# A change to a kernel

A Trainium2 kernel in raw Bass. Each change is traced through the code before it is run; then its result is given, and at the end why.

## The inputs

The reference program's inputs, by name, type and shape:

~~~text
x: float32 [16, 256, 512]
ctx_1024: float32 [16, 256, 512]
mask_Bx1x1xS2_if1: int32 [16, 1, 1, 256]
mask_BxS2_bk0: bool [16, 256]
L0_xattn_Wv: float32 [512, 512]
L0_xattn_bv: float32 [512]
L0_xattn_Wk: float32 [512, 512]
L0_xattn_bk: float32 [512]
L0_xattn_Wq: float32 [512, 512]
L0_xattn_bq: float32 [512]
L0_xattn_Wo: float32 [512, 512]
L0_xattn_bo: float32 [512]
L0_ffn_w_gate: float32 [2048, 512]
L0_ffn_w_up: float32 [2048, 512]
L0_ffn_w_down: float32 [512, 2048]
L1_xattn_ln_g: float32 [512]
L1_xattn_ln_b: float32 [512]
L1_xattn_Wq: float32 [512, 512]
L1_xattn_Wkv: float32 [512, 1024]
L1_xattn_Wo: float32 [512, 512]
L1_ffn_w_gate: float32 [8, 512]
L1_ffn_w1: float32 [8, 512, 256]
L1_ffn_w2: float32 [8, 256, 512]
L1_ffn_w3: float32 [8, 512, 256]
L1_ffn_sw1: float32 [512, 512]
L1_ffn_sw2: float32 [512, 512]
L1_ffn_sw3: float32 [512, 512]
L1_ffn_expert_bias: float32 [8]
~~~

## The kernel

This version passes the check below. Parts that the changes do not touch are left out, as marked.

~~~python
import concourse.bass as bass
from concourse import mybir
from contextlib import ExitStack
import math
F32 = mybir.dt.float32
F32R = mybir.dt.float32r
BF16 = mybir.dt.bfloat16
U32 = mybir.dt.uint32
ALU = mybir.AluOpType
ACT = mybir.ActivationFunctionType
AX = mybir.AxisListType
P = 128
BATCH, SEQ, DIM = 16, 256, 512
TOK = BATCH * SEQ
KC = DIM // P
QT = SEQ // P
# ... lines 17 to 23 left out
def wait_apart(engine, semaphore, count):
    if not isinstance(count, int) or count > 0:
        engine.wait_ge(semaphore, count)
        engine.nop(nofuse=True)
class Element:
    def __init__(self, index, parity, count, group=2):
        self.index, self.par, self.count, self.group = index + parity // group, parity % group, count, group
        self.n = group * self.index + self.par
    def plus(self, k):
        return Element(self.index, self.par + k, self.count, self.group)
    def has(self, k):
        return not isinstance(self.n, int) or self.n + k < self.count
    def dma(self):
        return self.index * 16 + 16
def run_elements(engine, count, iteration, ahead=2, group=2):
    for par in range(group):
        iteration(Element(0, par, count, group))
    with engine.Fori(1, (count - ahead) // group) as index:
        for par in range(group):
# ... lines 43 to 47 left out
    at = 0
# ... lines 49 to 53 left out
        at = end
def rows_of(t, el, tiles=QT):
    return t[bass.ts(el.n, tiles * P), :].rearrange("(t p) d -> p t d", p=P)
KB = 1024
# ... lines 58 to 90 left out
def attention_phase(nc, ctx, banks, tag, heads, x_in, ctx_in, mask_in, mask_value, x_out, w_views, q_bias, k_bias,
# ... lines 92 to 95 left out
    pairs = heads // 2
    QUADS = heads // 4
# ... lines 98 to 100 left out
    def sb(name, at, shape, dt=F32):
        return nc.alloc_sbuf_tensor_at(f"{tag}_{name}", shape, dt, offset=SB_BASE + at)
    smalls = [places["smalls"] * KB]
    def small(name, shape, dt=F32):
        at = smalls[0]
        smalls[0] += (math.prod(shape[1:]) * 4 + 31) // 32 * 32
        return sb(name, at, shape, dt)
    sems = []
    def sem(name):
        sems.append(ctx.enter_context(nc.semaphore(f"{tag}_{name}")))
        return sems[-1]
    def placed(name, shape, dt=F32):
        return sb(name, places[name] * KB, shape, dt)
    wv, wk, wq, wo = [placed(w, [P, 2, KC, DIM], F32R) for w in ("wv", "wk", "wq", "wo")]
# ... lines 115 to 120 left out
    xn = placed("xn", [P, QT, DIM])
# ... lines 122 to 125 left out
    OT_SETS = 1 if QUADS == 4 else 2
# ... lines 127 to 130 left out
    ident = small("ident", [P, P])
    cols = small("cols", [P, 6, KC])
    BQ, BK, BV, GAIN, LBIAS = range(5)
# ... lines 134 to 150 left out
    WEIGHTS = {"Wv": (MADE.index("Wv"), view_v, stage_v, wv), "Wk": (MADE.index("Wk"), view_k, stage_k, wk),
               "Wq": (MADE.index("Wq"), view_q, stage_q, wq), "Wo": (MADE.index("Wo"), view_o, stage_o, wo)}
    s_bank, x_bank, pt_bank, o_bank = banks[0:4], banks[4:6], banks[6], banks[7]
# ... lines 154 to 179 left out
    ALL, SPLIT = "tvkqo", "tkq"
# ... lines 181 to 189 left out
    def quads_left(el, q):
        return (el.n - batches) * QUADS + q if isinstance(el.n, int) and el.n >= batches - 2 else None
# ... lines 192 to 214 left out
        bias = {"q": BQ, "k": BK}[u[0]]
# ... lines 216 to 220 left out
    last = Element(0, batches - 1, batches)
    gone = {"x": (xn_ready, batches * QT), "context": (x_done, units.count(ALL, "tc1", last)),
            "xn": (x_done, units.count(ALL, "tx1", last)), "wv": (x_done, units.count(ALL, "v1", last)),
            "wk": (x_done, units.count(ALL, "k1", last)), "wq": (x_done, units.count(ALL, "q1", last)),
            "even q, k": (s_done, (batches - 1) * QUADS * S_SETS), "odd q, k": (s_done, batches * QUADS * S_SETS),
            "scores": (ttr_done, batches * heads * QT), "probs": (pt_done, batches * heads),
            "pT": (pv_done, batches * GROUPS), "o_bank": (otlo_done, batches * GROUPS),
            "values": (v_done, batches * QT), "work banks": (out_done, (batches - 1) * QT),
            "first scores bank": (out_done, batches * QT - 1), "all": (out_done, batches * QT)}
    made = {"rows": stored}
    def load_weight(sp, name, half=None):
        n, view, stage, _ = WEIGHTS[name]
# ... lines 233 to 247 left out
        for par in range(2):
# ... lines 249 to 272 left out
    def sync(sp, beside=None):
# ... lines 274 to 319 left out
        for par in range(2):
# ... lines 321 to 325 left out
        nc.gpsimd.affine_select(out=ident[:], in_=ident[:], compare_op=ALU.not_equal, fill=1.0, base=0,
                                pattern=[[-1, P]], channel_multiplier=1).then_inc(consts_ready, 1)
        pool.wait_ge(consts_ready, 2)
    LN_STEPS = 9 if normed_twice else 4
    def normalise(pool, el):
        step = [0]
        def chained(ins):
            step[0] += 1
            ins.then_inc(ln_step, 1)
            wait_apart(pool, ln_step, el.n * LN_STEPS + step[0])
        pool.wait_ge(stats_ready, el.n + 1)
        if not isinstance(el.n, int) or el.n > 0:
            wait_apart(pool, x_done, units.count(ALL, "tx1", el.plus(-1)))
        mean, var = mv[:, :, 0], mv[:, :, 1]
        chained(nc.gpsimd.tensor_scalar(ln[:, 0], var, 1.0, EPS, ALU.mult, ALU.add))
        chained(nc.gpsimd.tensor_tensor(ln[:, 1], ln[:, 0], neg_half[:], ALU.pow))
        r = ln[:, 1]
        if normed_twice:
            chained(nc.gpsimd.tensor_tensor(ln[:, 2], var, r, ALU.mult))
            chained(nc.gpsimd.tensor_tensor(ln[:, 0], ln[:, 2], r, ALU.mult))
            chained(nc.gpsimd.tensor_scalar(ln[:, 2], ln[:, 0], 1.0, EPS, ALU.mult, ALU.add))
            chained(nc.gpsimd.tensor_tensor(ln[:, 3], ln[:, 2], neg_half[:], ALU.pow))
            chained(nc.gpsimd.tensor_tensor(ln[:, 1], r, ln[:, 3], ALU.mult))
        chained(nc.gpsimd.tensor_tensor(ln[:, 4], mean, r, ALU.mult))
        chained(nc.gpsimd.tensor_scalar(ln[:, 5], ln[:, 4], -1.0, 0.0, ALU.mult, ALU.add))
        for t in range(QT):
            nc.gpsimd.tensor_scalar(xn[:, t], xbuf[el.par][:, t], r[:, t:t + 1], ln[:, 5, t:t + 1],
                                    ALU.mult, ALU.add).then_inc(xn_ready, 1)
# ... lines 354 to 359 left out
    def gpsimd(pool, beside=None):
# ... lines 361 to 406 left out
        n, _, stage, w = WEIGHTS[name]
# ... lines 408 to 419 left out
        src = bank_of(el, u)
# ... lines 421 to 440 left out
        n, _, stage, _ = WEIGHTS["Wq"]
# ... lines 442 to 457 left out
    def scalar(act, beside=None):
# ... lines 459 to 552 left out
    def lo_of_weight(dve, name, piece=None):
        n, _, stage, w = WEIGHTS[name]
# ... lines 555 to 557 left out
        last = nc.vector.tensor_tensor(lo[:, cut], stage[:, cut], hi[:, cut].bitcast(F32), ALU.subtract)
# ... lines 559 to 586 left out
    def lo_of(dve, el, u):
# ... lines 588 to 594 left out
        src = bank_of(el, u)
        if u[0] == "t":
            dst = {"c": cT, "x": xnT}[u[1]]
# ... lines 598 to 601 left out
        dst = {"q": qT, "k": kT}[u[0]]
        fs, bias = feature_rows(u)
# ... lines 604 to 607 left out
        else:
            for m, f in enumerate(fs):
                last = nc.vector.scalar_tensor_tensor(
# ... lines 611 to 623 left out
    def vector(dve, beside=None):
# ... lines 625 to 760 left out
        def iteration(el):
            for q in range(QUADS):
                (quad_of_16 if QUADS == 4 else quad_of_8)(el, q)
                if beside:
                    beside.vector_sums(dve, el, q)
                if beside and quads_left(el, q):
                    beside.vector_beside(dve, quads_left(el, q))
# ... lines 768 to 774 stand in the diff
    def query_bias(pe):
        n, _, stage, _ = WEIGHTS["Wq"]
# ... lines 777 to 784 left out
    def bank_free(pe, el, u):
        if u in BEHIND and last_batch(el):
            if u == "o0":
                pe.wait_ge(ttr_done, batches * heads * QT)
            else:
                pe.wait_ge(even_out, batches * pairs)
                pe.wait_ge(odd_out, batches * pairs)
            return
        v, ve = units.before_in_bank(u, el)
        if v is None:
            if prior:
                pe.wait_ge(*prior.gone["gate bank" if u == "tc0" else "up bank"])
# ... lines 797 to 803 left out
    def use(pe, el, u):
# ... lines 805 to 808 left out
        dst, t = bank_of(el, u), int(u[-1])
        if u[0] == "t":
            if u[1] == "x":
                pe.wait_ge(xn_ready, el.n * QT + t + 1)
                src = xn[:, t]
            else:
                pe.wait_ge(c_loaded[el.par], el.dma())
                src = cbuf[el.par][:, t]
            for k in range(KC):
                last = nc.tensor.transpose(dst[:, k * P:(k + 1) * P], src[:, k * P:(k + 1) * P], ident[:])
        elif u[0] in "vo":
            if u[0] == "v":
                pe.wait_ge(lo_done, units.count(SPLIT, f"tc{t}", el))
            src, w = (cT, wv) if u[0] == "v" else (oT[el.par % OT_SETS], wo)
# ... lines 823 to 829 left out
        else:
            w, src, need = (wq, xnT, "tx1") if u[0] == "q" else (wk, cT, "tc1")
# ... lines 832 to 843 left out
    def tensor_beside(pe, tile):
        if tile == 8:
            query_bias(pe)
# ... lines 847 to 852 left out
    def tensor(pe, beside=None):
# ... lines 854 to 858 left out
        def scores(el, q):
# ... lines 860 to 911 left out
        def iteration(el):
            for q in range(QUADS):
                ne, nq = next_quad(el, q)
                for j in range(4):
# ... lines 916 to 921 left out
                    if j == 0 and beside and QUADS == 4 and quads_left(el, q):
                        beside.tensor_totals_read(pe, quads_left(el, q))
# ... lines 924 to 926 left out
                            probs_v(ge, g)
# ... lines 928 to 939 stand in the diff
    phase = Phase(sync, gpsimd, scalar, vector, tensor, sems)
    phase.gone, phase.made = gone, made
    phase.sync_beside, phase.sync_between, phase.sync_behind = sync_beside, sync_between, sync_behind
    phase.gpsimd_beside = gpsimd_beside
    phase.scalar_beside, phase.scalar_units, phase.vector_beside = scalar_beside, scalar_units, vector_beside
    phase.vector_units = vector_units
    phase.tensor_beside, phase.tensor_units = tensor_beside, tensor_units
    return phase
def ternary_ffn_phase(nc, ctx, banks, tag, x_in, x_out, w_gate, w_up, w_down, prior, tiles=TOK // P):
    inner = w_gate.shape[0]
    NC = inner // DIM
    IK = inner // P
    WN = inner * DIM // P
    MAGIC = 1.5 * 2.0 ** 23
    QMAX = 127.0
    SLICES = 4
    PIECES = 16
    SN = WN // SLICES
    def sb(name, at, shape, dt=F32):
        return nc.alloc_sbuf_tensor_at(f"{tag}_{name}", shape, dt, offset=SB_BASE + at)
    sems = []
    def sem(name):
        sems.append(ctx.enter_context(nc.semaphore(f"{tag}_{name}")))
        return sems[-1]
    smalls = [195 * KB]
    def small(name, shape, dt=F32):
        at = smalls[0]
        smalls[0] += (math.prod(shape[1:]) * (4 if dt == F32 else 2) + 31) // 32 * 32
# ... lines 968 to 976 stand in the diff
    wd = sb("wd", 116 * KB, [P, IK, DIM], BF16)
    at = iter((0, 4, 12, 28, 44, 52, 60))
    resb = sb("resb", next(at) * KB, [P, 2, DIM])
    gate = sb("gate", next(at) * KB, [P, 4, DIM])
    hid = sb("hid", next(at) * KB, [P, 2, inner])
    hround = sb("hround", next(at) * KB, [P, 2, inner])
    hq = sb("hq", next(at) * KB, [P, 2, inner], BF16)
    hqT = sb("hqT", next(at) * KB, [P, 2, IK, P], BF16)
    xqT = sb("xqT", next(at) * KB, [P, 2, KC, P], BF16)
    part = sb("part", smalls[0], [P, 3, DIM])
# ... lines 987 to 993 stand in the diff
    winv = small("winv", [P, 3])
# ... lines 995 to 999 left out
    xmax = small("xmax", [P, 2, 3])
    xs = small("xs", [P, 2, 2])
# ... lines 1002 to 1024 stand in the diff
    (const_ready, x_loaded0, x_loaded1, r_loaded0, r_loaded1, stored0, stored1, bn_done, stats_ready, ln_step,
     xn_ready, xmax_ready, xmax_step, xs_ready, x_round, xq_ready, tx_out0, tx_out1, th_out00, th_out01, th_out10, th_out11,
     g_done, silu_done, u_done,
     h_done, hmax_step, hpart_ready, hs_ready, hmax_ready, h_round, hq_ready, d_done, out_done) = [sem(n) for n in (
# ... lines 1029 to 1032 left out
    tx_out, th_out = (tx_out0, tx_out1), ((th_out00, th_out01), (th_out10, th_out11))
    x_loaded, r_loaded, stored = (x_loaded0, x_loaded1), (r_loaded0, r_loaded1), (stored0, stored1)
    first = [Element(0, n, tiles) for n in range(4)]
    def rows(t, el):
# ... lines 1037 to 1041 left out
    def load_x(sp, el):
        src = rows(x_in, el)
        wait_apart(sp, xn_ready, el.n - 1)
        sp.dma_start(xbuf[:, el.par], src).then_inc(x_loaded[el.par], 16)
    def load_slice(sp, n, c):
# ... lines 1047 to 1052 stand in the diff
        return [2 * el.n, 2 * el.n + 1] if el.n < 2 else [el.n + 2] if el.n + 2 < PIECES else []
    def sync_sums(sp, el):
        for i in pieces_of(el):
            wait_apart(sp, w_abs, i)
            for n, w in enumerate((w_gate, w_up, w_down.rearrange("r (h c) -> (r h) c", c=DIM))):
                sp.dma_start(part[:, n], w[bass.ts(i, P), :]).then_inc(s_loaded, 16)
    def sync_first(sp):
        sp.wait_ge(*prior.gone["x"])
        load_slice(sp, 0, 0)
# ... lines 1062 to 1067 stand in the diff
        sp.wait_ge(*prior.gone["wv"])
        load_slice(sp, 1, 0)
        load_slice(sp, 1, 1)
# ... lines 1071 to 1087 stand in the diff
    def each_tile(iteration):
        for n in range(tiles):
            iteration(Element(n // 2, n % 2, tiles))
    def half_of_tile(half):
        return slice(half * HK * P, (half + 1) * HK * P)
    def number(el):
        return el.n if isinstance(el.n, int) else None
    def sync(sp, beside=None):
        def load_res(el):
# ... lines 1097 to 1106 stand in the diff
            sp.dma_start_transpose(hqT[:, el.par, half * HK:(half + 1) * HK],
                                   hq[:, el.par, half_of_tile(half)]).then_inc(th_out[half][el.par], 16)
# ... lines 1109 to 1118 stand in the diff
            if el.has(4):
                load_x(sp, el.plus(4))
            turn_h(el, 0)
            if el.has(1):
# ... lines 1123 to 1129 stand in the diff
            wait_apart(sp, out_done, el.n + 1)
            sp.dma_start(dst, resb[:, el.par]).then_inc(stored[el.par], 16)
        each_tile(iteration)
        if beside:
            beside.sync_behind(sp)
# ... lines 1135 to 1146 stand in the diff
        wait_apart(pool, w_loaded[n][c], 16)
        nc.gpsimd.tensor_scalar(raw[n][c][:], raw[n][c][:], winv[:, n:n + 1], MAGIC, ALU.mult, ALU.add) \
            .then_inc(w_rounded, 1)
    def normalise(pool, el):
        def chained(k, ins):
            ins.then_inc(ln_step, 1)
            wait_apart(pool, ln_step, el.n * 4 + k)
        wait_apart(pool, stats_ready, el.n + 1)
        l, m = ln[:, el.par], mv[:, el.par]
        chained(1, nc.gpsimd.tensor_scalar(l[:, 0:1], m[:, 1:2], 1.0, EPS, ALU.mult, ALU.add))
        chained(2, nc.gpsimd.tensor_tensor(l[:, 1:2], l[:, 0:1], neg_half[:], ALU.pow))
        chained(3, nc.gpsimd.tensor_tensor(l[:, 2:3], m[:, 0:1], l[:, 1:2], ALU.mult))
        chained(4, nc.gpsimd.tensor_scalar(l[:, 3:4], l[:, 2:3], -1.0, 0.0, ALU.mult, ALU.add))
        wait_apart(pool, xmax_ready, el.n - 1)
        nc.gpsimd.tensor_scalar(xn[:, el.par], xbuf[:, el.par], l[:, 1:2], l[:, 3:4],
                                ALU.mult, ALU.add).then_inc(xn_ready, 1)
    def gpsimd_beside(pool, step):
# ... lines 1164 to 1166 left out
            rounded(pool, 0, 1)
        elif step in (-9, -8):
# ... lines 1169 to 1190 stand in the diff
                cut = half_of_tile(half)
                if not isinstance(el.n, int) or el.n > 1:
# ... lines 1193 to 1207 stand in the diff
                beside.gpsimd_beside(pool, el.n)
            if el.has(1):
                round_h(el.plus(1))
        each_tile(iteration)
# ... lines 1212 to 1221 stand in the diff
        elif quad == -4:
            integer(act, 0, 2)
            integer(act, 0, 3)
        elif quad in (-3, -2):
# ... lines 1226 to 1229 left out
    def scalar(act, beside=None):
        act.wait_ge(*prior.gone["scores"])
        integer(act, 2, 0)
        integer(act, 2, 1)
        def silus(el, cs):
            for c in cs:
                act.wait_ge(g_done, el.n * NC + c + 1)
                wait_for(act, h_done, (el.n - 1) * NC + c + 1)
# ... lines 1238 to 1264 left out
    def vector_sums(dve, el, quad):
        pieces = pieces_of(el)
        for i in pieces[:1] if quad == 2 else pieces[1:] if quad == 3 else []:
            dve.wait_ge(s_loaded, i * 48 + 48)
            nc.vector.tensor_reduce(wsum[:, :, bass.ds(i, 1)], part[:], AX.X, ALU.add, apply_absolute_value=True) \
                .then_inc(w_abs, 1)
    def vector_scales(dve, quad):
        if quad == -8:
            dve.wait_ge(w_abs, PIECES)
            nc.vector.reduce_sum(wpart[:], wsum[:], AX.X).then_inc(w_part, 1)
        elif quad == -7:
            dve.wait_ge(w_total, 1)
            nc.vector.tensor_scalar(wmean[:], sum_bank[:, 0:3], 1.0 / (inner * DIM), None, ALU.mult).then_inc(w_scale, 1)
            dve.wait_ge(w_scale, 1)
# ... lines 1279 to 1288 stand in the diff
        nc.vector.bn_stats(stats[:, el.par], xbuf[:, el.par]).then_inc(bn_done, 1)
        wait_apart(dve, bn_done, el.n + 1)
        nc.vector.bn_aggr(mv[:, el.par], stats[:, el.par]).then_inc(stats_ready, 1)
    def x_scale(dve, el):
        dve.wait_ge(xn_ready, el.n + 1)
        wait_for(dve, x_round, el.n - 1)
        nc.vector.tensor_reduce(xmax[:, el.par, 0:1], xn[:, el.par], AX.X, ALU.max,
                                apply_absolute_value=True).then_inc(xmax_ready, 1)
        wait_apart(dve, xmax_ready, el.n + 1)
        quant_scales(dve, el, xmax[:, el.par], xmax_step)
        wait_for(dve, silu_done, (el.n - 1) * NC)
        for n in range(2):
# ... lines 1301 to 1322 stand in the diff
            dve.wait_ge(xs_ready, (el.n + 1) * 2)
            def largest(c):
                dve.wait_ge(h_done, el.n * NC + c + 1)
                nc.vector.tensor_reduce(hpart[:, el.par, c:c + 1], hid[:, el.par, c * DIM:(c + 1) * DIM], AX.X,
                                        ALU.max, apply_absolute_value=True).then_inc(hpart_ready, 1)
            for c in range(NC):
                dve.wait_ge(u_done, el.n * NC + c + 1)
                dve.wait_ge(silu_done, el.n * NC + c + 1)
                nc.vector.scalar_tensor_tensor(hid[:, el.par, c * DIM:(c + 1) * DIM], u_bank[c % 2][:],
                                               xs[:, el.par, 1:2], gate[:, c % 4], ALU.mult, ALU.mult) \
                    .then_inc(h_done, 1)
                if steady and c == 0 and el.has(1):
# ... lines 1335 to 1342 stand in the diff
            wait_apart(dve, hmax_ready, el.n + 1)
# ... lines 1344 to 1346 left out
        def rows_out(el):
            dve.wait_ge(r_loaded[el.par], el.dma())
            dve.wait_ge(hs_ready, el.n + 1)
# ... lines 1350 to 1358 stand in the diff
        def iteration(el):
            if el.has(1):
                hidden(el.plus(1))
            if beside and el.n == tiles - 1:
                beside.vector_units(dve)
            rows_out(el)
            if el.has(4):
                row_stats(dve, el.plus(4))
# ... lines 1367 to 1407 stand in the diff
                        last = nc.tensor.matmul(bank[c % 2][:], xqT[:, el.par, k], w[:, k, c * DIM:(c + 1) * DIM],
                                                start=(k == 0), stop=(k == KC - 1))
                    last.then_inc(done, 1)
        def down(el, beside):
# ... lines 1412 to 1439 stand in the diff
    phase.gone, phase.made = gone, made
# ... lines 1441 to 1449 stand in the diff
    EXPERTS, HID = w1.shape[0], w1.shape[2]
# ... lines 1451 to 1453 left out
    TILES = 4
    WIDE = TILES * P
# ... lines 1456 to 1458 left out
    def sb(name, at, shape, dt=F32):
        return nc.alloc_sbuf_tensor_at(f"{tag}_{name}", shape, dt, offset=SB_BASE + at)
    sems = []
    def sem(name):
        sems.append(ctx.enter_context(nc.semaphore(f"{tag}_{name}")))
        return sems[-1]
    def row_of_smalls(start):
        at = [start]
        def small(name, shape, dt=F32):
            here = at[0]
            at[0] += (math.prod(shape[1:]) * 4 + 31) // 32 * 32
            return sb(name, here, shape, dt)
        return small
    sw = [sb(n, at * KB, [P, 2, KC, DIM], F32R) for n, at in (("s1", 64), ("s3", 132), ("s2", 100))]
    raw = [[sb(f"raw{n}_{half}", at * KB, [P, 2, DIM]) for half, at in enumerate(places)]
# ... lines 1474 to 1481 left out
    xn = sb("xn", 156 * KB, [P, TILES, DIM])
# ... lines 1483 to 1495 left out
    ident = early("ident", [P, P])
# ... lines 1497 to 1503 left out
    small = row_of_smalls(116 * KB)
# ... lines 1505 to 1509 left out
        small(n, te) for n in ("lg", "expo", "prob", "score", "masked", "rank", "chosen")]
# ... lines 1511 to 1518 left out
    lower_e, before = [small(n, [P, EXPERTS, EXPERTS]) for n in ("lower_e", "before")]
    counts = small("counts", [P, groups, EXPERTS])
    csum, run_start, run_end, fold, bias_row, expert_no = [
        small(n, [P, EXPERTS]) for n in ("csum", "run_start", "run_end", "fold", "bias_row", "expert_no")]
# ... lines 1523 to 1525 left out
    l_bank, t_bank, g_bank, u_bank, z_bank = banks[0], banks[1:5], banks[5], banks[6], banks[7]
# ... lines 1527 to 1543 left out
    first = [Element(0, n, groups) for n in range(3)]
    last = Element(LAST // 2, LAST % 2, groups)
    turns = [(n, k) for n in range(3) for k in range(KC)]
# ... lines 1547 to 1552 left out
    def number(g):
        return g.n if isinstance(g.n, int) else None
# ... lines 1555 to 1565 left out
        for i, (u, f, half) in enumerate(halves):
# ... lines 1567 to 1575 left out
        for half in range(2):
            sp.dma_start(raw[n][half][:], view[:, 2 * half:2 * half + 2]).then_inc(w_loaded[n], 16)
    def load_x(sp, g):
        src = x_in[bass.ts(g.n, WIDE), :].rearrange("(t p) d -> p t d", p=P)
        wait_apart(sp, xn_ready, g.n * TILES)
        sp.dma_start(xbuf[:], src).then_inc(x_loaded, 16)
# ... lines 1582 to 1594 left out
        for par in range(2):
# ... lines 1596 to 1602 left out
    def sync(sp):
# ... lines 1604 to 1608 left out
        def load_r(g, h):
            src = half_rows(x_in, g, h)
# ... lines 1611 to 1615 left out
        def store(g, h):
            dst = half_rows(out, g, h)
# ... lines 1618 to 1637 left out
        run_elements(sp, groups, iteration, ahead=4)
# ... lines 1639 to 1649 left out
    def normalise(pool, g):
        def chained(k, ins):
            ins.then_inc(ln_step, 1)
            wait_apart(pool, ln_step, g.n * 4 + k)
        wait_apart(pool, stats_ready, g.n + 1)
        mean, var = mv[:, :, 0], mv[:, :, 1]
        chained(1, nc.gpsimd.tensor_scalar(ln[:, 0], var, 1.0, EPS, ALU.mult, ALU.add))
        chained(2, nc.gpsimd.tensor_tensor(ln[:, 1], ln[:, 0], neg_half[:], ALU.pow))
        chained(3, nc.gpsimd.tensor_tensor(ln[:, 2], mean, ln[:, 1], ALU.mult))
        chained(4, nc.gpsimd.tensor_scalar(ln[:, 3], ln[:, 2], -1.0, 0.0, ALU.mult, ALU.add))
        for t in range(TILES):
            wait_apart(pool, tx_done, (g.n - 1) * TILES + t + 1)
            nc.gpsimd.tensor_scalar(xn[:, t], xbuf[:, t], ln[:, 1, t:t + 1], ln[:, 3, t:t + 1],
                                    ALU.mult, ALU.add).then_inc(xn_ready, 1)
    def gpsimd_constants(pool):
        pass
    def gpsimd_beside(pool, step):
        if step == -8:
# ... lines 1668 to 1674 left out
            nc.gpsimd.affine_select(out=ident[:], in_=ident[:], compare_op=ALU.not_equal, fill=1.0,
                                    base=0, pattern=[[-1, P]], channel_multiplier=1).then_inc(ident_ready, 1)
# ... lines 1677 to 1679 left out
    def gpsimd(pool):
# ... lines 1681 to 1697 left out
        nc.gpsimd.affine_select(out=lower_e[:], in_=lower_e[:], compare_op=ALU.is_gt, fill=0.0, base=0,
                                pattern=[[1, EXPERTS], [-1, EXPERTS]], channel_multiplier=0).then_inc(consts_ready, 1)
        nc.gpsimd.memset(ones[:], 1.0).then_inc(consts_ready, 1)
        for t, pattern, each in ((position[:], [[2 * P, tiles], [1, 2]], 2), (choice_no[:], [[1, 2]], 0),
                                 (expert_no[:], [[1, EXPERTS]], 0)):
# ... lines 1703 to 1850 left out
    def vector_behind(dve):
        for t in ROWS_TURNED[-1, 3]:
            lo_x(dve, first[0], t)
        dve.wait_ge(zeros_ready, 2)
        for at in (EXPERTS, 3 * EXPERTS):
            ins = nc.vector.tensor_copy(xT_first[:, :, at:at + EXPERTS],
                                        t_bank[0][:].rearrange("p (k n) -> p k n", k=KC)[:, :, 0:EXPERTS])
        ins.then_inc(first_ready, 1)
# ... lines 1859 to 2012 left out
    def turn(pe, bank, src, done):
        for k in range(KC):
            ins = nc.tensor.transpose(bank[:, k * P:(k + 1) * P], src[:, k * P:(k + 1) * P], ident[:])
        ins.then_inc(done, 1)
    def turn_x(pe, g, ts=range(TILES)):
        for t in ts:
            pe.wait_ge(xn_ready, g.n * TILES + t + 1)
            wait_for(pe, tx_lo, (g.n - 1) * TILES + t + 1)
            if t == 0:
                wait_for(pe, lg_read, 0 if number(g) == 1 else g.n)
            turn(pe, t_bank[t], xn[:, t], tx_done)
    def tensor_ahead(pe, quad, j):
        if (quad, j) in ((-2, 3), (-1, 0)):
            pe.wait_ge(w_lo, SHARED - 1 if quad == -2 else SHARED)
    def tensor_beside(pe, quad, j):
        for i in TURNED.get((quad, j), ()):
            n, k = turns[i]
            if i == 0:
                pe.wait_ge(cleared, 1)
                pe.wait_ge(ident_ready, 1)
                pe.wait_ge(*prior.gone["values"])
            elif i == SHARED:
                pe.wait_ge(*prior.gone["scores"])
            if k == 0:
                pe.wait_ge(w_loaded[n], 32)
            if 2 <= i < SHARED:
                pe.wait_ge(w_lo, i - 1)
            elif i >= SHARED + 3:
                pe.wait_ge(w_lo, i - 2)
            for o in range(KC):
                ins = nc.tensor.transpose(turn_bank(i)[:, o * P:(o + 1) * P], raw[n][o // 2][:, o % 2, k * P:(k + 1) * P],
                                          ident[:])
            ins.then_inc(w_turned, 1)
        if (quad, j) == (-1, 1):
            pe.wait_ge(gate_loaded, 16)
            pe.wait_ge(*prior.gone["work banks"])
            for k in range(KC):
                ins = nc.tensor.transpose(g_bank[:, k * EXPERTS:(k + 1) * EXPERTS],
                                          raw_gate[0:EXPERTS, k * P:(k + 1) * P], ident[0:EXPERTS, 0:EXPERTS])
            ins.then_inc(gate_turned, 1)
        if (quad, j) in ROWS_TURNED:
            pe.wait_ge(w_lo, len(turns))
            turn_x(pe, first[0], ROWS_TURNED[quad, j])
    def tensor_behind(pe):
        pass
# ... lines 2058 to 2200 left out
    phase = Phase(sync, gpsimd, scalar, vector, tensor, sems)
    phase.sync_first, phase.sync_sums, phase.sync_beside, phase.sync_behind = sync_first, sync_sums, sync_beside, sync_behind
    phase.gpsimd_constants, phase.gpsimd_beside = gpsimd_constants, gpsimd_beside
    phase.scalar_slot, phase.scalar_beside = scalar_slot, scalar_beside
    phase.vector_slot, phase.vector_sums, phase.vector_beside = vector_slot, vector_sums, vector_beside
    phase.vector_behind = vector_behind
    phase.tensor_ahead, phase.tensor_beside, phase.tensor_behind = tensor_ahead, tensor_beside, tensor_behind
    return phase
def decoder_kernel(nc, x, ctx_1024, mask_if, mask_bk, a_wv, a_bv, a_wk, a_bk, a_wq, a_bq, a_wo, a_bo, f_gate, f_up, f_down,
# ... lines 2210 to 2212 left out
    def internal(name, shape):
        return nc.dram_tensor(name, shape, F32, kind="Internal").ap()
# ... lines 2215 to 2223 left out
        banks = [ctx.enter_context(nc.psum_tensor(f"bank{i}", [P, 512], F32)) for i in range(8)]
# ... lines 2225 to 2283 left out
~~~

## The check

Each version is built for the chip and then run in the instruction-level simulator with its race detector on. The run must end, and the outputs must be finite and agree with the reference within bounds. A version can fail by a data race, a semaphore race, a deadlock, NaN or inf, wrong values, a read of memory that it has not written, or a refusal by the build. The simulator fills memory that was never written with NaN and refuses most reads of bytes that still belong to an earlier tile. The race detector takes semaphore waits and drains, with what follows from them, as order. Queue order serves between TensorE's matmuls and transposes, except in the row-tile case below; on another engine it does not order a compute instruction's write after an earlier compute instruction's read, whatever the distance. It also counts as data races, when nothing orders them, two engines on one PSUM bank and 32-partition quadrant, reads included; two matmuls from different row tiles of one tiling mode into one bank and quadrant; and two Pool instructions in which different Q7 cores both read or both write the same 16 partitions, the cores being counted from each operand's start partition. A wait on an engine's compute instruction covers its earlier compute instructions. Most reads of SBUF or PSUM bytes last written under another tensor's name are refused, padding included.

## Change 1, to the kernel above

~~~diff
--- before.py
+++ after.py
@@ -768,7 +768,7 @@
         run_elements(dve, batches, iteration)
         last = Element(0, batches - 1, batches)
         attn_lo(last, GROUPS - 1)
-        if beside:
+        if beside and QUADS == 2:
             beside.vector_behind(dve)
         for t in range(QT):
             rows_out(dve, last, t)
@@ -928,12 +928,12 @@
                     if beside and QUADS == 2 and quads_left(el, q):
                         beside.tensor_ahead(pe, quads_left(el, q), j)
                     use_slot(el, q, j)
-                    if beside and quads_left(el, q):
+                    if beside and QUADS == 2 and quads_left(el, q):
                         beside.tensor_beside(pe, quads_left(el, q), j)
         run_elements(pe, batches, iteration)
         last = Element(0, batches - 1, batches)
         probs_v(last, GROUPS - 1)
-        if beside:
+        if beside and QUADS == 2:
             beside.tensor_behind(pe)
         for u in BEHIND:
             use(pe, last, u)
@@ -968,9 +968,21 @@
         return sb(name, at, shape, dt)
     raw = [[sb(f"raw{n}_{c}", at * KB, [P, SN]) for c, at in enumerate(places)]
            for n, places in enumerate(((0, 8, 32, 40), (16, 24, 48, 56), (100, 108, 132, 140)))]
-    tern = [[sb(f"tern{n}_{c}", at * KB, [P, SN], BF16) for c, at in enumerate(places)]
-            for n, places in enumerate(((96, 0, 4, 8), (12, 32, 36, 40), (188, 100, 104, 108)))]
-    PLACE_FREE = (0, 1, 1, 2, 2, 3, 3, 4, 0, 9, 9, 10)
+    PLACE_FREE = (0, 1, 2, 2, 3, 3, 4, 4, 0, 9, 9, 10)
+    def ints(name, at, blocks):
+        return sb(name, at * KB, [P, KC, blocks, P], BF16)
+    single = [ints(f"tern0_{c}", at, SLICES) for c, at in enumerate((203, 0))]
+    pairs = [ints("tern0_23", 4, 2 * SLICES), ints("tern1_01", 32, 2 * SLICES), ints("tern1_23", 40, 2 * SLICES)]
+    tern2 = [ints(f"tern2_{c}", at, KC) for c, at in enumerate((188, 100, 104, 108))]
+    def pair_of(n, c):
+        return pairs[0] if n == 0 else pairs[1 + c // 2]
+    def integers_of(n, c):
+        if n == 2:
+            return tern2[c][:]
+        if n == 0 and c < 2:
+            return single[c][:]
+        at = c % 2 * SLICES
+        return pair_of(n, c)[:, :, at:at + SLICES]
     wg = sb("wg", 64 * KB, [P, KC, inner], BF16)
     wu = sb("wu", 80 * KB, [P, KC, inner], BF16)
     xbuf = sb("xbuf", 96 * KB, [P, 2, DIM])
@@ -987,7 +999,6 @@
     xn = small("xn", [P, 2, DIM])
     xq = small("xq", [P, 2, DIM], BF16)
     ones = small("ones", [P, P])
-    ident = small("ident", [P, P], BF16)
     wscale = small("wscale", [P, 3])
     wsum = small("wsum", [P, 3, PIECES])
     wpart = small("wpart", [P, 3])
@@ -1002,23 +1013,15 @@
     hmax = small("hmax", [P, 2, 3])
     hpart = small("hpart", [P, 2, NC])
     hs = small("hs", [P, 2, 1])
-    (s_loaded, w_abs, w_part, w_total, w_scale, w_rounded, w_integer, w_turned, w_out,
-     consts_ready, ident_zero) = [sem(n) for n in (
-         "s_loaded w_abs w_part w_total w_scale w_rounded w_integer w_turned w_out "
-         "consts_ready ident_zero").split()]
+    (s_loaded, w_abs, w_part, w_total, w_scale, w_rounded, w_integer,
+     consts_ready) = [sem(n) for n in (
+         "s_loaded w_abs w_part w_total w_scale w_rounded w_integer "
+         "consts_ready").split()]
+    w_turned = [[sem(f"w_turned{n}_{half}") for half in range(2)] for n in range(3)]
+    W_TURNS = ((8, 4), (4, 4), (4, 4))
     w_loaded = [[sem(f"w_loaded{i}_{c}") for c in range(SLICES)] for i in range(3)]
-    turns = []
-    for n, dst in enumerate((wg, wu)):
-        for half in range(IK // 8):
-            for k in range(KC):
-                turns.append((n, dst[:, k, half * 1024:(half + 1) * 1024],
-                              [(o // 4, o % 4 * DIM + k * P) for o in range(half * 8, half * 8 + 8)]))
-    for ik in range(0, IK, 2):
-        turns.append((2, wd[:, ik:ik + 2].rearrange("p a b -> p (a b)"),
-                      [(ik // 4, o * DIM + (ik + a) % 4 * P) for a in range(2) for o in range(KC)]))
-    HALF = KC
-    g_bank, u_bank = [banks[2], banks[6]], [banks[3], banks[7]]
-    th_bank, d_bank = [b[:].bitcast(BF16) for b in banks[4:6]], banks[0]
+    g_bank, u_bank = [banks[2], banks[4]], [banks[3], banks[5]]
+    d_bank = banks[0]
     HALVES = 2
     HK = IK // HALVES
     sum_bank = banks[7][:, SEQ:]
@@ -1047,6 +1050,26 @@
         view = (w_gate, w_up, w_down)[n].rearrange("(t p) c -> p t c", p=P)
         cut = view[:, :, c * DIM:(c + 1) * DIM] if n == 2 else view[:, 4 * c:4 * c + 4]
         sp.dma_start(raw[n][c][:].rearrange("p (t c) -> p t c", c=DIM), cut).then_inc(w_loaded[n][c], 16)
+    def turn_slice(sp, n, c):
+        w = (wg, wu)[n]
+        sp.wait_ge(w_integer, n * SLICES + c + 1)
+        for k in range(KC):
+            sp.dma_start_transpose(w[:, k, c * DIM:(c + 1) * DIM].rearrange("p (o n) -> p o n", n=P),
+                                   integers_of(n, c)[:, k].rearrange("p o n -> p (o n)")) \
+              .then_inc(w_turned[n][c // 2], 16)
+    def turn_pair(sp, n, half):
+        w = (wg, wu)[n]
+        sp.wait_ge(w_integer, n * SLICES + 2 * half + 2)
+        for k in range(KC):
+            sp.dma_start_transpose(w[:, k, half * 1024:(half + 1) * 1024].rearrange("p (o n) -> p o n", n=P),
+                                   pair_of(n, 2 * half)[:, k].rearrange("p o n -> p (o n)")) \
+              .then_inc(w_turned[n][half], 16)
+    def turn_down(sp, c):
+        sp.wait_ge(w_integer, 2 * SLICES + c + 1)
+        for a in range(0, KC, 2):
+            sp.dma_start_transpose(wd[:, KC * c + a:KC * c + a + 2].rearrange("p a (o n) -> p (a o) n", n=P),
+                                   tern2[c][:, a:a + 2].rearrange("p a o n -> p (a o n)")) \
+              .then_inc(w_turned[2][c // 2], 16)
     def pieces_of(el):
         if not isinstance(el.n, int):
             return [el.n + 2]
@@ -1062,6 +1085,10 @@
     def sync_beside(sp):
         sp.wait_ge(*prior.gone["context"])
         load_slice(sp, 0, 1)
+        sp.wait_ge(*prior.gone["xn"])
+        sp.wait_ge(prior.made["rows"][0], 16)
+        for el in first[:2]:
+            load_x(sp, el)
         sp.wait_ge(*prior.gone["even q, k"])
         load_slice(sp, 0, 2)
         load_slice(sp, 0, 3)
@@ -1071,17 +1098,25 @@
         sp.wait_ge(*prior.gone["wk"])
         load_slice(sp, 1, 2)
         load_slice(sp, 1, 3)
+    def turn_x(sp, el):
+        wait_apart(sp, u_done, (el.n - 1) * NC)
+        wait_apart(sp, xq_ready, el.n + 1)
+        sp.dma_start_transpose(xqT[:, el.par], xq[:, el.par]).then_inc(tx_out[el.par], 16)
     def sync_behind(sp):
+        sp.wait_ge(*prior.gone["wq"])
+        turn_slice(sp, 0, 0)
+        turn_slice(sp, 0, 1)
+        turn_pair(sp, 0, 1)
         sp.wait_ge(*prior.gone["odd q, k"])
         load_slice(sp, 2, 0)
         load_slice(sp, 2, 1)
-        sp.wait_ge(w_turned, HALF)
-        sp.wait_ge(prior.made["rows"][0], 16)
-        for el in first[:2]:
-            load_x(sp, el)
+        turn_pair(sp, 1, 0)
         sp.wait_ge(*prior.gone["probs"])
         load_slice(sp, 2, 2)
         load_slice(sp, 2, 3)
+        turn_pair(sp, 1, 1)
+        turn_x(sp, first[0])
+        turn_x(sp, first[1])
     gone = {"x": (xn_ready, tiles), "xn": (xq_ready, tiles), "hidden": (h_round, tiles * HALVES), "gates": (h_done, tiles * NC),
             "gate bank": (silu_done, tiles * NC), "up bank": (h_done, tiles * NC), "all": (out_done, tiles)}
     made = {"rows": stored}
@@ -1097,10 +1132,6 @@
             src, prev = rows(x_in, el), el.plus(-2)
             wait_apart(sp, stored[el.par], prev.dma())
             sp.dma_start(resb[:, el.par], src).then_inc(r_loaded[el.par], 16)
-        def turn_x(el):
-            wait_apart(sp, u_done, (el.n - 1) * NC)
-            wait_apart(sp, xq_ready, el.n + 1)
-            sp.dma_start_transpose(xqT[:, el.par], xq[:, el.par]).then_inc(tx_out[el.par], 16)
         def turn_h(el, half):
             wait_apart(sp, d_done, el.n - 1)
             wait_apart(sp, hq_ready, el.n * HALVES + half + 1)
@@ -1109,10 +1140,12 @@
         sp.wait_ge(prior.made["rows"][1], 16)
         for el in first[2:]:
             load_x(sp, el)
-        turn_x(first[0])
-        turn_x(first[1])
-        sp.wait_ge(w_turned, 4 * HALF)
+        for half in range(2):
+            sp.wait_ge(w_turned[0][half], W_TURNS[0][half] * 16)
         load_res(first[0])
+        sp.wait_ge(*prior.gone["all"])
+        for c in range(SLICES):
+            turn_down(sp, c)
         def iteration(el):
             if beside and number(el):
                 beside.sync_beside(sp, el.n)
@@ -1123,7 +1156,7 @@
                 load_res(el.plus(1))
             turn_h(el, 1)
             if el.has(2):
-                turn_x(el.plus(2))
+                turn_x(sp, el.plus(2))
             if beside and number(el):
                 beside.sync_between(sp, el.n)
             dst = rows(x_out, el)
@@ -1135,12 +1168,8 @@
         for par in range(2):
             sp.wait_ge(stored[par], tiles // 2 * 16)
     def gpsimd_constants(pool):
-        nc.gpsimd.memset(ident[:], 0.0).then_inc(ident_zero, 1)
         nc.gpsimd.memset(ones[:], 1.0).then_inc(consts_ready, 1)
         nc.gpsimd.memset(neg_half[:], -0.5).then_inc(const_ready, 1)
-        pool.wait_ge(ident_zero, 1)
-        nc.gpsimd.affine_select(out=ident[:], in_=ident[:], compare_op=ALU.not_equal, fill=1.0, base=0,
-                                pattern=[[-1, P]], channel_multiplier=1).then_inc(consts_ready, 1)
         pool.wait_ge(const_ready, 1)
     def rounded(pool, n, c):
         pool.wait_ge(w_scale, 3)
@@ -1169,22 +1198,25 @@
             rounded(pool, 0, step + 11)
         elif -7 <= step <= -4:
             rounded(pool, 1, step + 7)
+        elif step == -3:
+            normalise(pool, first[0])
+            normalise(pool, first[1])
         elif step == -2:
             rounded(pool, 2, 0)
         elif step == -1:
-            normalise(pool, first[0])
-            normalise(pool, first[1])
+            quantise_x(pool, first[0])
+            quantise_x(pool, first[1])
             rounded(pool, 2, 1)
+    def quantise_x(pool, el):
+        wait_apart(pool, xmax_step, el.n * 2 + 2)
+        nc.gpsimd.tensor_scalar(xn[:, el.par], xn[:, el.par], xmax[:, el.par, 2:3], MAGIC,
+                                ALU.mult, ALU.add).then_inc(x_round, 1)
+        wait_apart(pool, x_round, el.n + 1)
+        if not isinstance(el.n, int) or el.n > 1:
+            wait_apart(pool, tx_out[el.par], el.plus(-2).dma())
+        nc.gpsimd.tensor_scalar(xq[:, el.par], xn[:, el.par], -MAGIC, 1.0,
+                                ALU.add, ALU.mult).then_inc(xq_ready, 1)
     def gpsimd(pool, beside=None):
-        def quantise_x(el):
-            wait_apart(pool, xmax_step, el.n * 2 + 2)
-            nc.gpsimd.tensor_scalar(xn[:, el.par], xn[:, el.par], xmax[:, el.par, 2:3], MAGIC,
-                                    ALU.mult, ALU.add).then_inc(x_round, 1)
-            wait_apart(pool, x_round, el.n + 1)
-            if not isinstance(el.n, int) or el.n > 1:
-                wait_apart(pool, tx_out[el.par], el.plus(-2).dma())
-            nc.gpsimd.tensor_scalar(xq[:, el.par], xn[:, el.par], -MAGIC, 1.0,
-                                    ALU.add, ALU.mult).then_inc(xq_ready, 1)
         def round_h(el):
             wait_apart(pool, hmax_step, el.n * 2 + 2)
             for half in range(HALVES):
@@ -1193,15 +1225,13 @@
                     wait_apart(pool, hq_ready, (el.n - 2) * HALVES + half + 1)
                 nc.gpsimd.tensor_scalar(hround[:, el.par, cut], hid[:, el.par, cut], hmax[:, el.par, 2:3], MAGIC,
                                         ALU.mult, ALU.add).then_inc(h_round, 1)
-        quantise_x(first[0])
         rounded(pool, 2, 2)
-        quantise_x(first[1])
         rounded(pool, 2, 3)
         normalise(pool, first[2])
         round_h(first[0])
         def iteration(el):
             if el.has(2):
-                quantise_x(el.plus(2))
+                quantise_x(pool, el.plus(2))
             if el.has(3):
                 normalise(pool, el.plus(3))
             if beside and number(el):
@@ -1212,10 +1242,11 @@
     def integer(act, n, c):
         act.wait_ge(w_rounded, n * SLICES + c + 1)
         wait_for(act, w_integer, PLACE_FREE[n * SLICES + c])
-        nc.scalar.activation(tern[n][c][:], raw[n][c][:], ACT.Copy, bias=-MAGIC).then_inc(w_integer, 1)
+        src = raw[n][c][:].rearrange("p (t k j) -> p t k j", t=SLICES, k=KC)
+        dst = integers_of(n, c).rearrange("p k t j -> p t k j")
+        nc.scalar.activation(dst, src, ACT.Sign, bias=-MAGIC).then_inc(w_integer, 1)
     def scalar_beside(act, quad):
         if quad == -6:
-            act.wait_ge(*prior.gone["xn"])
             integer(act, 0, 0)
         elif quad == -5:
             integer(act, 0, 1)
@@ -1279,10 +1310,6 @@
             nc.vector.tensor_scalar(wscale[:], wmean[:], 1e-5, None, ALU.max).then_inc(w_scale, 1)
             dve.wait_ge(w_scale, 2)
             nc.vector.reciprocal(winv[:], wscale[:]).then_inc(w_scale, 1)
-    def turned(dve, numbers):
-        for i in numbers:
-            dve.wait_ge(w_turned, i + 1)
-            nc.vector.tensor_scalar(turns[i][1], th_bank[i % 2][:], 1.0, -1.0, ALU.min, ALU.max).then_inc(w_out, 1)
     def row_stats(dve, el):
         dve.wait_ge(x_loaded[el.par], el.dma())
         wait_for(dve, ln_step, (el.n - 1) * 4)
@@ -1301,22 +1328,13 @@
             nc.vector.tensor_tensor(xs[:, el.par, n:n + 1], xmax[:, el.par, 1:2], wscale[:, n:n + 1],
                                     ALU.mult).then_inc(xs_ready, 1)
     def vector_beside(dve, quad):
-        if quad == -3:
-            turned(dve, [0, 1])
-        elif quad == -2:
-            turned(dve, [4])
-        elif quad == -1:
-            turned(dve, [8, 9])
-    def vector_between(dve, quad):
-        if quad == -2:
-            turned(dve, [2, 3])
-        elif quad == -1:
-            turned(dve, [5, 6, 7])
+        if quad == -4:
             row_stats(dve, first[0])
             row_stats(dve, first[1])
-    def vector_behind(dve):
-        turned(dve, [10, 11])
-        x_scale(dve, first[0])
+    def vector_between(dve, quad):
+        if quad == -1:
+            x_scale(dve, first[0])
+            x_scale(dve, first[1])
     def vector(dve, beside=None):
         def hidden(el, steady=True):
             wait_for(dve, h_round, (el.n - 1) * HALVES)
@@ -1335,8 +1353,6 @@
                     x_scale(dve, el.plus(1))
                 if c > 0:
                     largest(c - 1)
-                if isinstance(el.n, int) and el.n == 1 and c in (1, 2):
-                    turned(dve, range((3 + c) * HALF, (4 + c) * HALF))
             largest(NC - 1)
             dve.wait_ge(hpart_ready, (el.n + 1) * NC)
             nc.vector.reduce_max(hmax[:, el.par, 0:1], hpart[:, el.par], AX.X).then_inc(hmax_ready, 1)
@@ -1350,9 +1366,6 @@
             dve.wait_ge(d_done, el.n + 1)
             nc.vector.scalar_tensor_tensor(resb[:, el.par], d_bank[:], hs[:, el.par], resb[:, el.par],
                                            ALU.mult, ALU.add).then_inc(out_done, 1)
-        turned(dve, [12, 13])
-        x_scale(dve, first[1])
-        turned(dve, [14, 15])
         row_stats(dve, first[2])
         hidden(first[0], steady=False)
         row_stats(dve, first[3])
@@ -1367,41 +1380,22 @@
             if beside and el.n:
                 beside.vector_beside(dve, el.n)
         each_tile(iteration)
-    def turn(pe, numbers):
-        for i in numbers:
-            n, _, src = turns[i]
-            pe.wait_ge(w_integer, n * SLICES + max(c for c, _ in src) + 1)
-            if i >= 2:
-                pe.wait_ge(w_out, i - 1)
-            for k, (c, at) in enumerate(src):
-                last = nc.tensor.transpose(th_bank[i % 2][:, k * P:(k + 1) * P], tern[n][c][:, at:at + P], ident[:])
-            last.then_inc(w_turned, 1)
     def tensor_totals(pe, quad):
         if quad == -7:
-            pe.wait_ge(consts_ready, 2)
+            pe.wait_ge(consts_ready, 1)
             pe.wait_ge(w_part, 1)
             nc.tensor.matmul(sum_bank[:, 0:3], ones[:], wpart[:], start=True, stop=True).then_inc(w_total, 1)
     def tensor_totals_read(pe, quad):
         if quad == -7:
             pe.wait_ge(w_scale, 1)
-    def tensor_beside(pe, quad, head):
-        if (quad, head) == (-3, 2):
-            pe.wait_ge(*prior.gone["work banks"])
-            turn(pe, [0])
-        elif (quad, head) == (-3, 3):
-            turn(pe, [1])
-        elif quad == -2 and head > 0:
-            turn(pe, [1 + head])
-        elif quad == -1:
-            turn(pe, ([5], [6], [7, 8], [9])[head])
-    def tensor_behind(pe):
-        turn(pe, [10, 11])
     def tensor(pe, beside=None):
-        turn(pe, [12, 13, 14, 15])
         def gate_up(el, cs):
             if cs[0] == 0:
                 pe.wait_ge(tx_out[el.par], el.dma())
             for c in cs:
+                if el.n == 0 and c % 2 == 0:
+                    for n in range(2):
+                        pe.wait_ge(w_turned[n][c // 2], W_TURNS[n][c // 2] * 16)
                 for w, bank, done, read in ((wg, g_bank, g_done, silu_done), (wu, u_bank, u_done, h_done)):
                     wait_for(pe, read, el.n * NC + c - 1)
                     for k in range(KC):
@@ -1412,28 +1406,23 @@
             wait_for(pe, out_done, el.n)
             if beside and number(el):
                 beside.tensor_beside(pe, el.n)
-            if isinstance(el.n, int) and el.n == 0:
-                pe.wait_ge(w_out, len(turns))
+            if el.n == 0:
+                pe.wait_ge(*prior.gone["all"])
             for half in range(HALVES):
+                if el.n == 0:
+                    pe.wait_ge(w_turned[2][half], W_TURNS[2][half] * 16)
                 pe.wait_ge(th_out[half][el.par], el.dma())
                 for k in range(half * HK, (half + 1) * HK):
                     last = nc.tensor.matmul(d_bank[:], hqT[:, el.par, k], wd[:, k], start=(k == 0), stop=(k == IK - 1))
             last.then_inc(d_done, 1)
-        pe.wait_ge(*prior.gone["all"])
-        pe.wait_ge(w_out, 4 * HALF)
+        pe.wait_ge(*prior.gone["scores"])
+        pe.wait_ge(*prior.gone["o_bank"])
         gate_up(first[0], range(NC))
         def iteration(el):
-            if isinstance(el.n, int) and el.n == 0:
-                gate_up(el.plus(1), [0, 1])
-                turn(pe, range(4 * HALF, 5 * HALF))
-                gate_up(el.plus(1), [2])
-                turn(pe, range(5 * HALF, 6 * HALF))
-            elif el.has(1):
-                gate_up(el.plus(1), range(NC - 1))
-            if beside and number(el) == tiles - 1:
+            if el.has(1):
+                gate_up(el.plus(1), range(NC))
+            if beside and el.n == tiles - 1:
                 beside.tensor_units(pe)
-            if el.has(1):
-                gate_up(el.plus(1), range(NC - 1, NC))
             down(el, beside)
         each_tile(iteration)
     phase = Phase(sync, gpsimd, scalar, vector, tensor, sems)
@@ -1441,9 +1430,8 @@
     phase.sync_sums, phase.sync_first, phase.sync_beside, phase.sync_behind = sync_sums, sync_first, sync_beside, sync_behind
     phase.gpsimd_constants, phase.gpsimd_beside, phase.scalar_beside = gpsimd_constants, gpsimd_beside, scalar_beside
     phase.vector_sums, phase.vector_scales, phase.vector_beside = vector_sums, vector_scales, vector_beside
-    phase.vector_between, phase.vector_behind = vector_between, vector_behind
+    phase.vector_between = vector_between
     phase.tensor_totals, phase.tensor_totals_read = tensor_totals, tensor_totals_read
-    phase.tensor_beside, phase.tensor_behind = tensor_beside, tensor_behind
     return phase
 def routed_ffn_phase(nc, ctx, banks, tag, x_in, out, w_gate, w1, w2, w3, sw1, sw2, sw3, expert_bias, prior, spent, cleared,
                      tiles=TOK // P):
~~~

### Trace

**1. Hunks in order.**
- Attention DVE and PE: the `vector_behind`, `tensor_beside` and `tensor_behind` hooks now run only for `QUADS == 2`.
- FFN buffers: `tern` is replaced by `single`, `pairs` and `tern2`, with a new `PLACE_FREE`.
- `ident`, `w_out` and the single `w_turned` are removed. Six `w_turned[n][half]` semaphores arrive, with `W_TURNS`.
- PSUM: `g_bank` is now banks 2 and 4, `u_bank` banks 3 and 5, and `d_bank` stays bank 0.
- SP: transposing DMAs `turn_slice`, `turn_pair`, `turn_down`. `turn_x` moves to `sync_behind` and the first x loads to `sync_beside`.
- Pool: `normalise` at step -3, `quantise_x` at step -1.
- ScalarE: `integer` uses `ACT.Sign` and writes a permuted layout.
- DVE: `row_stats` at -4, `x_scale` at -1, and `turned` is gone.
- PE: transposes are gone. `gate_up` waits for weights at c = 0 and c = 2 of tile 0, and `prior.gone["all"]` moves into `down`.

**2. Space and `PLACE_FREE`.** `WN` = 2048·512/128 = 8192, so `SN` = 2048 and each raw slice is 8 KiB. raw0 is at 0, 8, 32, 40; raw1 at 16, 24, 48, 56; raw2 at 100, 108, 132, 140.
- tern0_1 at 0-4 covers raw0_0: 1 integer needed, 1 given.
- tern0_23 at 4-12 covers raw0_0 and raw0_1: 2 needed, 2 given.
- tern1_01 at 32-40 covers raw0_2: 3 and 3. tern1_23 at 40-48 covers raw0_3: 4 and 4.
- tern2 at 100, 104 and 108 needs 9, 9 and 10, and has them.

The table is right. tern0_0 at 203-207 KiB starts above the FFN smalls: `part` fills 195-201, `ones` adds 512 bytes, and the printed small arrays after it take a few hundred bytes. What attention holds there, and `SB_BASE`, are left out.

**3. Do the integers come out right?** raw holds MAGIC + round(w·winv). Adding -MAGIC and taking the sign gives -1, 0 or 1, which is what the old min/max clamp gave. The source view (t, k, j) and destination view (k, t, j) agree in shape. The bias is the same constant on another function. The Trainium skill's ScalarE page allows immediates for bias. How this builder materialises one for `Sign` is not printed.

**4. Transposes.** `turn_slice` takes block (o, n) of feature group k and writes `w[:, k, c*DIM + o*P + n]`, the old mapping with o = 4c + t. `turn_pair` does it over 1024 columns. `turn_down` writes `wd[:, 4c+a]` with (a, o) blocks, as the old list did. All are bf16, 128 partitions, SBUF destination, issued from SP. They share one transposing stream. Counts: w_turned[0][0] gets 4 + 4 = 8 DMAs, w_turned[0][1] gets 4, w_turned[1] gets 4 and 4, and w_turned[2] gets 2·2 per half. These match `W_TURNS`.

**5. Could the moved waits hang?** DVE at -4 needs x_loaded, from SP after `gone["xn"]` and the first stored rows. The old ScalarE step -6 already needed `gone["xn"]`. Pool at -3 needs stats from DVE at -4. DVE between at -1 needs xn_ready 2, from Pool at -3. Pool at -1 needs xmax_step 4, from that DVE step. SP's `turn_x` needs xq_ready 2, from Pool. `wait_apart(sp, u_done, (el.n - 1) * NC)` is 0 or negative for both tiles. No cycle is visible in the printed lines; hook placement inside attention is left out.

**6. PSUM without `gone["all"]`.** Tile 0 writes banks 2 and 3 at c = 0, and 4 and 5 at c = 1. The new waits on "scores" and "o_bank" cover the final score reads. The last batch's final output writing the first scores bank concerns bank 0, and `down` now waits for "all" before touching it. Earlier work-bank reads by DVE precede its final `ttr_done`. The other readers' lines are left out, so nothing is charged here.

**7. SBUF overlays of the running phase.** These sit over the integer buffers and the raw slices: resb 0-4, gate 4-12, hid 12-28, hround 28-44, hq 44-52, hqT 52-60, xqT 60-62.
- resb over tern0_1: `load_res(first[0])` follows SP's waits on 128 and 64 of w_turned[0]. Closed.
- xqT over raw1_3: `turn_pair(1, 1)` waited w_integer 8 on SP before `turn_x`. Closed.
- hid over raw0_1 and raw1: those reads precede w_integer 6, which precedes the w_turned[1][0] transposes that PE awaits. Closed.
- hround over tern1_01 and tern1_23: Pool needs `hmax` of tile 0, hence u_done 4, hence the c = 2 waits on w_turned[1][1]. Closed.

**8. gate over tern0_23: who orders it?** `tern0_23` occupies 4-12 KiB and is read by `turn_pair(sp, 0, 1)`, which increments `w_turned[0][1]`. `gate[:, 0]` is 4-6 KiB. That is exactly the k = 0 row of tern0_23, since each k row is 8·128·2 = 2 KiB.

By hand: PE at c = 0 of tile 0 waits `tx_out[0] >= 16`, `w_turned[0][0] >= 128` and `w_turned[1][0] >= 64`, runs its matmuls and increments g_done to 1. ScalarE in `silus` waits `g_done >= 1`, its h_done target being negative, and the Silu result goes to the `gate` slot that DVE later reads as `gate[:, c % 4]`. The wait `w_turned[0][1] >= 64` first appears on PE at c = 2, after g_done has passed 1 and 2. So gate slots 0 and 1 may be overwritten with no wait on the second gate half.

**9. Does another path close step 8?** `turn_pair(0, 1)` is issued before `turn_pair(1, 0)` and `turn_x`, both of which PE waits for. The Trainium skill's DMA page says completion is not FIFO per issuing engine. It grants that an earlier descriptor has finished reading only within one queue of one SDMA engine, and calls the completion semaphore the ordering an author has. The check's queue-order allowance names TensorE only. SP's own wait on w_turned[0][1] is in `sync`, and reaches others through the DMAs issued after it, the first being `load_res(first[0])`, whose r_loaded is used only in `rows_out`. The final integers wait w_rounded and w_integer, which no transpose increments. Unchanged ScalarE lines cannot wait on this newly made semaphore list. The old code held all of `gate_up` behind `w_out, 4 * HALF`, so this gap is new.

**10. Remaining places.** The next attention's "gate bank" and "up bank" waits cover all silu_done and h_done. Tile 31's `gate_up` is issued in iteration 30, before `tensor_units`. `xn` written at step -3 overlays `part`, whose last read precedes w_scale. Both are sound.

**11. Weighing.** Step 8 is the one unordered pair found: the SP transposing DMA's read of tern0_23 against ScalarE's write of gate slots 0 and 1. Whether it is reported depends on the detector not crediting SP queue order between DMAs. The `Sign` bias and the space at 203 KiB are smaller unknowns. The forecast is a data race.

Verdict before the run: it fails with a data race (chance of passing: 41 in 100).

### Result

The version passed the check.

## Why change 1 passed

A near version failed with a data race:

~~~text
PsumBankConflict: PSUM bank conflict (core 0): PE WRITE(bank6) and the earlier DVE READ(bank6) both use PSUM bank 6, partitions 0-31, and nothing orders them: the earlier instruction is DVE instruction #1686 and engine PE is only synchronized with DVE instructions through #1684.
Prior Instruction I-8091 : DVE TensorTensor wait:S[a_x_done]>=192 out=[dt.float32@a_resb_66_set+1536:[[2048, 128], [1, 512]]] in=[dt.float32@bank6_set:[[512, 128], [1, 512]], dt.float32@a_resb_66_set+1536:[[2048, 128], [1, 512]]] op=AluOpType.add  update:S[a_out_done]++1
[cut]
~~~

From that version to this one:

~~~diff
--- before.py
+++ after.py
@@ -1021,5 +1021,5 @@
     W_TURNS = ((8, 4), (4, 4), (4, 4))
     w_loaded = [[sem(f"w_loaded{i}_{c}") for c in range(SLICES)] for i in range(3)]
-    g_bank, u_bank = [banks[2], banks[6]], [banks[3], banks[7]]
+    g_bank, u_bank = [banks[2], banks[4]], [banks[3], banks[5]]
     d_bank = banks[0]
     HALVES = 2
@@ -1407,4 +1407,6 @@
             if beside and number(el):
                 beside.tensor_beside(pe, el.n)
+            if el.n == 0:
+                pe.wait_ge(*prior.gone["all"])
             for half in range(HALVES):
                 if el.n == 0:
~~~

The easiest place to break was the removal of `pe.wait_ge(*prior.gone["all"])` from in front of `gate_up(first[0], range(NC))`. The replacement waits, "scores" and "o_bank", do not cover attention's last output rows.

The near version's message shows those rows. A DVE `TensorTensor` updating `a_out_done` still reads bank6, and PE is ordered only through DVE #1684, while the reader is #1686. The near version had `g_bank` on banks 2 and 6, so tile 0's c = 1 matmul is the likely PE write. In the kernel before the change, the early "all" wait protected the same bank.

Here `g_bank, u_bank = [banks[2], banks[4]], [banks[3], banks[5]]` keeps `gate_up` off banks 6 and 7. The remaining overlap is `d_bank = banks[0]`, the first scores bank. `down` at tile 0 waits `prior.gone["all"]`, that is `out_done` at `batches * QT`, before writing it. That wait alone was not run.

The deciding rule, in the check's terms, the message and the Trainium skill's PSUM page, is that two engines on one bank and quadrant need an order even when one only reads.

The SBUF overlay of `gate` on `tern0_23` also ran clean. The likely order is through the later SP transposes whose semaphores PE awaits.

On a chip. No chip run of this version is shown, and a pass in the simulator leaves that open.

The trace in hindsight. Step 9 went wrong. It cited "completion is not FIFO per issuing engine" and the order of reads within one queue of one SDMA engine, but did not apply that order engine by engine. The same DMA page says a semaphore increment lands only after every earlier write from that SDMA engine, and its counterexample is a later k = 1 DMA.

The later `turn_pair(sp, 1, 0)` and `turn_x(sp, first[0])` span 128 partitions, so by the page's rule they likely use all 16 engines. A full count on each then implies that the earlier `turn_pair(sp, 0, 1)` has finished. PE waits for both before `g_done` reaches 1, which orders the write of `gate`. Which of these facts the detector credits is not shown. Step 9 never worked out k.

Step 6 reached the right result but placed only bank 0 among the last outputs. `gone` lists "first scores bank" at `batches * QT - 1` and "all" at `batches * QT`, so one more output follows. The near message puts a late `out_done` read in bank6. The step never asked why banks 6 and 7 had been given up.

To carry over. When a "previous phase done" wait is moved later, list every PSUM bank written before its new place against the previous phase's last readers. Before calling two DMAs of one issuing queue unordered, work out k for the later one whose full count is awaited.
